# A change to a kernel

A Trainium2 kernel in raw Bass. Each change is traced through the code before it is run; then its result is given, and at the end why.

## The inputs

From the reference program:

~~~python
kernel_name = 'mk_conv_preact_d4_conv_nchw16_r4_758e38'
~~~

The reference program's inputs, by name, type and shape:

~~~text
x: float32 [8, 16, 128, 128]
L0_conv_weights: float32 [16, 16, 3, 3]
L0_conv_biases: float32 [16]
L2_conv_weight: float32 [16, 16, 3, 3]
L3_conv_K: float32 [3, 3, 16, 16]
~~~

## The kernel

This version passes the check below. Parts that the changes do not touch are left out, as marked.

~~~python
import concourse.bass as bass
import numpy as np
from concourse import mybir
from contextlib import ExitStack
B, C, H, W = 8, 16, 128, 128
G = 8
GC = C // G
EPS = 1e-5
TAPS = 3
WIN = 8
OUT_ROWS = WIN - TAPS + 1
NBLK = -(-H // OUT_ROWS)
LAST_ROW = H + 1 - WIN
OP = OUT_ROWS * C
FULL = (NBLK - 1) * OUT_ROWS
SPLIT_G = [(0, 4), (4, 4), (8, 4), (12, 4), (16, 4), (20, 2)]
NG = len(SPLIT_G)
WN = TAPS * OP
NMAT = 4
ROUNDS = C // (2 * NMAT)
NCHK = C // NMAT
STEPS = 5
# ... lines 23 to 27 left out
K_HOT = K_TAP + TAPS * OUT_ROWS
K_EDGE = K_HOT + G
K_ALL = K_EDGE + 4
def window_row(k):
    return OUT_ROWS * k - 1 if k < NBLK - 1 else LAST_ROW
# ... lines 33 to 35 left out
    row, ch = q // C, q % C
# ... lines 37 to 58 left out
    return c
def at(per, b, n=0):
    return b * per + n
def wait(eng, sem, value):
# ... lines 63 to 69 stand in the diff
    with ctx:
        def sb(name, shape, dt=f32):
            return ctx.enter_context(nc.sbuf_tensor(name, shape, dt))
        def pb(name, shape):
            return ctx.enter_context(nc.psum_tensor(name, shape, f32))
        def sem(name):
            return ctx.enter_context(nc.semaphore(name))
# ... lines 77 to 82 left out
        onehot = cst[:, K_HOT:K_HOT + G]
# ... lines 84 to 121 left out
        cA, cC, cD = Conv("A", w0), Conv("C", w2), Conv("D", w3)
        s_pad = sem("pad_C_ready")
        bias = sb("bias", [OP, 1])
        x1 = sb("x1", [H, C, W])
        x2 = sb("x2", [H, C, W])
        DN = sb("DN", [H, C, W])
        st = sb("st", [128, G, 6])
        dev = sb("dev", [128, 2, G * 2])
        tB = sb("tB", [128, 6, G])
        tC = sb("tC", [128, 6, G])
        pick = sb("pick", [128, 2, G])
        R = [[sb(f"R{s}{j}", [128, NMAT, 128]) for j in range(2)] for s in range(2)]
        V = [sb(f"V{ch}", [128, NMAT, 128]) for ch in range(NCHK)]
        U = [sb(f"U{ch}", [128, NMAT, 128]) for ch in range(NCHK)]
# ... lines 136 to 139 left out
        scl = sb("scl", [128, 4, C])
        conv_ps = [pb(f"conv_ps{i}", [128, 4, W]) for i in range(2)]
        R_ps = [pb(f"R_ps{s}", [128, NMAT, 128]) for s in range(2)]
        V_ps = [pb(f"V_ps{s}", [128, NMAT, 128]) for s in range(2)]
        win_ps = pb("win_ps", [128, 512])
        row_ps = pb("row_ps", [128, 512])
        s_x1 = sem("x1_rows_loaded")
        sB_bn, sB_sum, sB_ve, sB_sd, sB_ready = (sem(f"rows_B_{n}") for n in ("stat", "sum", "var", "sqrt", "ready"))
        sC_bn, sC_sum, sC_ve, sC_sd, sC_ready = (sem(f"rows_C_{n}") for n in ("stat", "sum", "var", "sqrt", "ready"))
        s_chainB = sem("chain_B")
        s_chainC = sem("chain_rows_C")
# ... lines 151 to 159 left out
        s_V0s = sem("V0_scaled")
        s_R0 = sem("R0_ready")
        s_Rp = sem("R_product")
        s_Vp = sem("V_product")
# ... lines 164 to 181 stand in the diff
                              x[bass.ds(b, 1), :, lo:hi, :].rearrange("b c h w -> (b h) c w"))\
                    .then_inc(cA.s_win, 16)
        def rows_from_windows(eng, b, g):
            if g == 0:
                wait(eng, s_x2, at(NCHK, b))
            eng.wait_ge(cA.s_out, at(NG, b, g + 1))
            k0, kn = SPLIT_G[g]
            for k in range(k0, k0 + kn):
                if k < NBLK - 1:
                    eng.dma_start(x1[OUT_ROWS * k:OUT_ROWS * (k + 1), :, :], cA.out[:, k, :])\
                        .then_inc(s_x1, 16)
# ... lines 193 to 208 stand in the diff
            o, w, last = cC.out, cD.win, NBLK - 1
            above = window_row(last) - OUT_ROWS * (last - 1)
            below = OUT_ROWS * last - (LAST_ROW + 1)
            sp.dma_start(w[C:C + OP, :, :], o[:, :, :]).then_inc(cD.s_win, 16)
            sp.dma_start(w[0:C, 1:last, :], o[OP - C:OP, 0:last - 1, :]).then_inc(cD.s_win, 16)
            sp.dma_start(w[0:C, last, :], o[above * C:(above + 1) * C, last - 1, :]).then_inc(cD.s_win, 16)
            sp.dma_start(w[(WIN - 1) * C:, 0:last - 1, :], o[0:C, 1:last, :]).then_inc(cD.s_win, 16)
            sp.dma_start(w[(WIN - 1) * C:, last - 1, :], o[below * C:(below + 1) * C, last, :])\
                .then_inc(cD.s_win, 16)
        def store_y(sp, b):
# ... lines 219 to 225 stand in the diff
                    if k < NBLK - 1:
                        sp.dma_start(rows(OUT_ROWS * k, OUT_ROWS * (k + 1)), cD.out[:, k, :]).then_inc(s_y, 16)
                    else:
                        first = FULL - (LAST_ROW + 1)
                        sp.dma_start(rows(FULL, H - 1), cD.out[first * C:OP - C, k, :]).then_inc(s_y, 16)
        def newton(dve, link, inv, ve, sd, t1, t2):
            link(dve.reciprocal(t1, sd))
            link(dve.tensor_tensor(t2, t1, t1, ALU.mult))
            link(dve.tensor_tensor(t2, t2, ve, ALU.mult))
            link(dve.tensor_scalar(t2, t2, -0.5, 1.5, ALU.mult, ALU.add))
            link(dve.tensor_tensor(inv, t1, t2, ALU.mult))
        class Chain:
            def __init__(self, eng, s, per, b, done=0):
                self.eng, self.s, self.per, self.b, self.n = eng, s, per, b, done
            def __call__(self, ins):
                self.n += 1
                ins.then_inc(self.s, 1)
                self.eng.wait_ge(self.s, at(self.per, self.b, self.n))
        MEAN, NEG, VE, SD, T1, T2, INV, OUTB, DEV, ADD, SPARE = 0, 1, 2, 3, 4, 5, 6, 7, 8, 10, 12
# ... lines 245 to 260 stand in the diff
            link(dve.tensor_copy(col(c, MEAN), win_ps[:, 0:1]))
            link(dve.tensor_scalar(col(c, DEV, 2), c.mv[:, :, 0], col(c, MEAN), None, ALU.subtract))
            link(dve.tensor_tensor(col(c, DEV, 2), col(c, DEV, 2), col(c, DEV, 2), ALU.mult))
            dve.tensor_tensor(col(c, DEV, 2), col(c, DEV, 2), c.mv[:, :, 1], ALU.add).then_inc(c.s_stat, 1)
            link(dve.tensor_scalar(col(c, ADD, 2), edge_drop, col(c, MEAN), None, ALU.mult))
            link(dve.tensor_scalar(col(c, NEG), col(c, MEAN), -1.0, None, ALU.mult))
            dve.tensor_scalar(c.win[:, 0, :], c.win[:, 0, :], edge_keep[:, 0:1], col(c, ADD),
                              ALU.mult, ALU.add)
            if c is cA:
                link(dve.tensor_tensor(col(c, OUTB, rows=OP), col(c, MEAN, rows=OP), bias[:, :], ALU.add))
            else:
                link(dve.tensor_copy(col(c, OUTB), col(c, MEAN)))
            dve.tensor_scalar(c.win[:, NBLK - 1, :], c.win[:, NBLK - 1, :], edge_keep[:, 1:2],
                              col(c, ADD + 1), ALU.mult, ALU.add).then_inc(c.s_fix, 1)
        def win_stats_3(dve, c, b):
            link = Chain(dve, c.s_chain, NWIN, b, 7)
            dve.wait_ge(c.s_sum, at(2, b, 2))
# ... lines 278 to 284 stand in the diff
            link(dve.tensor_copy(c.w[:, 0, :], c.scaled[:, :]))
            dve.tensor_tensor(c.w[:, 1, :], c.scaled[:, :], c.w[:, 0, :].bitcast(f32), ALU.subtract)\
                .then_inc(c.s_w, 1)
        def low_parts(dve, c, b, g):
            k0, kn = SPLIT_G[g]
            dve.wait_ge(c.s_dh, at(NG, b, g + 1))
            dve.scalar_tensor_tensor(c.d[:, 1, k0:k0 + kn, 1:W + 1], c.win[:, k0:k0 + kn, :], col(c, MEAN),
                                     c.d[:, 0, k0:k0 + kn, 1:W + 1].bitcast(f32),
                                     ALU.subtract, ALU.subtract).then_inc(c.s_dl, 1)
        def high_parts(act, c, b, g):
            k0, kn = SPLIT_G[g]
            if g == 0:
                act.wait_ge(c.s_fix, at(1, b, 1))
                wait(act, c.s_acc, at(NG, b))
                if c is cC:
                    act.wait_ge(c.s_win, at(16 * n_x2, b, 16 * n_x2))
            act.activation(c.d[:, 0, k0:k0 + kn, 1:W + 1], c.win[:, k0:k0 + kn, :], ACT.Identity,
                           bias=col(c, NEG)).then_inc(c.s_dh, 1)
        def win_mean(pe, c, b):
            pe.wait_ge(c.s_stat, at(2, b, 1))
            pe.matmul(win_ps[:, 0:1], sel_main, c.mv[:, 0, 0:1], start=True, stop=False)
            pe.matmul(win_ps[:, 0:1], sel_last, c.mv[:, 1, 0:1], start=False, stop=True).then_inc(c.s_sum, 1)
        def win_var(pe, c, b):
            pe.wait_ge(c.s_stat, at(2, b, 2))
# ... lines 309 to 320 stand in the diff
            link(dve.tensor_reduce(mean, row_ps[:, 0:2 * G].rearrange("p (g a) -> p g a", a=2), AX.X, ALU.add))
            d, sq = dev[:, 0, :], dev[:, 1, :]
            link(dve.tensor_tensor(d.rearrange("p (g a) -> p g a", a=2),
                                   halves[:, :, 1].rearrange("p (g a) -> p g a", a=2),
# ... lines 325 to 336 stand in the diff
                      st[:, :, :].rearrange("p g (a t) -> p (g a) t", t=3)[:, :, 1],
                      start=True, stop=True).then_inc(s_sum, 1)
        def row_var(pe, s_bn, s_sum, b):
# ... lines 340 to 346 stand in the diff
                pe.wait_ge(c.s_w, at(1, b, 1))
# ... lines 348 to 354 stand in the diff
            elif prev is not None:
                pe.wait_ge(prev[0].s_out, at(NG, prev[1], NG - 1 + g))
            n = 0
            for dx in range(TAPS):
                for wp, dp in ((0, 0), (0, 1), (1, 0)):
                    ins = pe.matmul(conv_ps[g % 2][0:OP, 0:kn, :], c.w[:, wp, dx * OP:(dx + 1) * OP],
                                    c.d[:, dp, k0:k0 + kn, dx:dx + W], start=n == 0, stop=n == 8)
                    n += 1
            ins.then_inc(c.s_acc, 1)
        def conv_out(act, c, b, g):
            k0, kn = SPLIT_G[g]
            act.wait_ge(c.s_acc, at(NG, b, g + 1))
            if g == 0:
                if c is cA:
                    wait(act, s_x1, at(16 * n_x1, b))
# ... lines 370 to 376 stand in the diff
                           bias=col(c, OUTB, rows=OP)).then_inc(c.s_out, 1)
        def copy_column(pool, out, in_):
            p, *n = out.shape
            ones = ones_all[0:p, 0:int(np.prod(n))]
            if len(n) == 3:
                ones = ones.rearrange("p (a k o) -> p a k o", a=n[0], o=1)
            else:
                ones = ones.unsqueeze(2)
            return pool.tensor_tensor(out, in_, ones, ALU.mult)
# ... lines 386 to 389 left out
        per_R = NCHK * (STEPS - 1)
        per_V = NCHK * (STEPS - 1)
        per_Vp = NCHK * STEPS
        T_ps = [V_ps[0], V_ps[1], conv_ps[0], conv_ps[1]]
        def n_R(r, k, s):
            return 2 * (STEPS - 1) * r + 2 * k + s + 1
        def n_Vp(r, k, s):
            return 2 * STEPS * r + 2 * k + s + 1
# ... lines 398 to 404 stand in the diff
            s = ch % 2
            if ch >= 2:
                pe.wait_ge(s_R, at(per_R, b, n_R(0, STEPS - 2, s)))
            for m in range(NMAT):
                ins = pe.matmul(R_ps[s][:, m, :], DN[:, NMAT * ch + m, :], DN[:, NMAT * ch + m, :],
                                start=True, stop=True)
            ins.then_inc(s_Gr, 1)
        def pe_norms(pe, b, prev):
            if prev:
                for g in range(NG_EARLY):
                    conv_group(pe, cC, b - 1, g, (cD, b - 2) if not isinstance(b, int) or b >= 2 else (cA, b))
            wait(pe, s_x2, at(NCHK, b))
            for ch in range(NCHK):
# ... lines 418 to 424 stand in the diff
                    ins = pe.transpose(T_ps[ch][:, m, :], DN[:, NMAT * ch + m, :], ident)
                ins.then_inc(s_T, 1)
            pe_gram(pe, b, 0)
# ... lines 428 to 432 left out
                .then_inc(s_nT, 1)
            if prev:
                conv_group(pe, cC, b - 1, NG_EARLY + 1, None, True)
# ... lines 436 to 441 stand in the diff
                Rk = R[s][(k + r) % 2]
                if k == 0:
                    pe.wait_ge(s_R0, at(NCHK, b, ch + 1))
                    pe.wait_ge(s_V0, at(NCHK, b, ch + 1))
                    if r > 0:
                        pe.wait_ge(s_x2, at(NCHK, b, ch - 1))
                else:
                    pe.wait_ge(s_R, at(per_R, b, n_R(r, k - 1, s)))
                if k < STEPS - 1:
                    for m in range(NMAT):
                        ins = pe.matmul(R_ps[s][:, m, :], Rk[:, m, :], Rk[:, m, :], start=True, stop=True)
# ... lines 453 to 457 left out
                for m in range(NMAT):
                    ins = pe.matmul(V_ps[s][:, m, :], Rk[:, m, :], V[ch][:, m, :], start=True, stop=True)
                ins.then_inc(s_Vp, 1)
        def pe_cycle(pe, i, prev, nxt, nxt2):
            pe_norms(pe, i, prev)
            if nxt:
# ... lines 464 to 494 stand in the diff
                conv_group(pe, cC, i, g, (cD, i - 1))
            win_mean(pe, cD, i)
            win_var(pe, cD, i)
            for g in range(NG):
                conv_group(pe, cD, i, g, (cC, i))
        def act_sqrt(act, s_ve, s_sd, out, in_, b):
            act.wait_ge(s_ve, at(1, b, 1))
            act.activation(out, in_, ACT.Sqrt).then_inc(s_sd, 1)
        def act_norms(act, b, prev):
# ... lines 504 to 506 left out
            for ch in (0, 1, 2, 3):
                act.wait_ge(s_T, at(NCHK, b, ch + 1))
                act.activation(V[ch][:, :, :], T_ps[ch][:, :, :], ACT.Copy).then_inc(s_V0, 1)
# ... lines 510 to 565 stand in the diff
                conv_out(act, cC, i, g)
            win_sqrt(act, cD, i)
            for g in range(NG):
                high_parts(act, cD, i, g)
            for g in range(NG):
# ... lines 571 to 577 stand in the diff
                dve.wait_ge(s_DN, at(NCHK, b, ch + 1))
                dve.tensor_reduce(sums[:, 0, NMAT * ch:NMAT * (ch + 1)], DN[:, NMAT * ch:NMAT * (ch + 1), :],
                                  AX.X, ALU.add, apply_absolute_value=True)
            for ch in range(NCHK):
                dve.wait_ge(s_V0, at(NCHK, b, ch + 1))
                ins = dve.tensor_reduce(sums[:, 1, NMAT * ch:NMAT * (ch + 1)], V[ch][:, :, :],
# ... lines 584 to 594 left out
            ins = dve.tensor_tensor(scl[:, 3, :].rearrange("p (g a) -> p g a", a=GC),
# ... lines 596 to 598 left out
        def dve_R0(dve, b, ch):
            s = ch % 2
            dve.wait_ge(s_Gr, at(NCHK, b, ch + 1))
            if ch >= 2:
                dve.wait_ge(s_Vp, at(per_Vp, b, n_Vp(0, STEPS - 2, s)))
            for m in range(NMAT):
                ins = dve.scalar_tensor_tensor(R[s][ch // 2][:, m, :], R_ps[s][:, m, :],
# ... lines 606 to 686 stand in the diff
            pool.wait_ge(sB_bn, at(2, b, 2))
            wait(pool, s_x2, at(NCHK, b))
            for ch in range(NCHK):
                gs = slice(ch * NMAT // GC, (ch + 1) * NMAT // GC)
                pool.tensor_tensor(
                    DN[:, NMAT * ch:NMAT * (ch + 1), :].rearrange("p (g a) w -> p g (a w)", a=GC),
# ... lines 693 to 698 stand in the diff
                pool.tensor_tensor(U[ch][:, :, :], V[ch][:, :, :],
                                   scl[:, 3, NMAT * ch:NMAT * (ch + 1)].unsqueeze(2)
# ... lines 701 to 719 stand in the diff
            cycle(eng, 1, True, True, True)
            with eng.Fori(2, B - 2) as i:
                cycle(eng, i, True, True, True)
# ... lines 723 to 725 left out
        def _(sp):
            sp.dma_start(cst[:, :], consts).then_inc(s_cst, 16)
            for j in range(OUT_ROWS):
                sp.dma_start(bias[j * C:(j + 1) * C, :], b0.rearrange("(c a) -> c a", a=1)).then_inc(s_wld, 16)
# ... lines 730 to 750 stand in the diff
        @block.scalar
        def _(act):
            win_sqrt(act, cA, 0)
            for g in range(NG):
# ... lines 755 to 761 stand in the diff
        @block.vector
        def _(dve):
            for c in (cA, cD):
                dve.memset(c.win[:, 0, :], 0.0)
                ins = dve.memset(c.win[:, NBLK - 1, :], 0.0)
# ... lines 767 to 773 left out
            for c in (cA, cC, cD):
                base = c.base[:, :].rearrange("p (x r c) -> p x r c", x=TAPS, r=OUT_ROWS)
                tmp = c.scaled[:, :].rearrange("p (x r c) -> p x r c", x=TAPS, r=OUT_ROWS)
                for dy in range(TAPS):
                    dve.tensor_tensor(
# ... lines 779 to 781 left out
                        ALU.mult).then_inc(s_toep, 1)
                    n += 1
                    dve.wait_ge(s_toep, n)
                    if dy:
# ... lines 786 to 798 stand in the diff
        def _(pe):
            pe.wait_ge(s_cst, 16)
            pe.wait_ge(s_init, 7)
# ... lines 802 to 809 left out
def kernel(x, L0_conv_weights, L0_conv_biases, L2_conv_weight, L3_conv_K):
# ... lines 811 to 816 left out
        "w0": taps(np.transpose(np.asarray(L0_conv_weights), (1, 2, 3, 0))),
        "b0": np.ascontiguousarray(L0_conv_biases),
        "w2": taps(np.transpose(np.asarray(L2_conv_weight)[:, :, ::-1, ::-1], (1, 2, 3, 0))),
        "w3": taps(np.asarray(L3_conv_K).reshape(C, TAPS, TAPS, C)),
        "consts": shape_constants(),
    }
    nc = bacc.Bacc("TRN2", target_bir_lowering=False, num_devices=1)
# ... lines 824 to 829 stand in the diff
~~~

## The check

Each version is built for the chip and then run in the instruction-level simulator with its race detector on. The run must end, and the outputs must be finite and agree with the reference within bounds. A version can fail by a data race, a semaphore race, a deadlock, NaN or inf, wrong values, a read of memory that it has not written, or a refusal by the build. The simulator fills memory that was never written with NaN and refuses most reads of bytes that still belong to an earlier tile. The race detector takes semaphore waits and drains, with what follows from them, as order. Queue order serves between TensorE's matmuls and transposes, except in the row-tile case below; on another engine it does not order a compute instruction's write after an earlier compute instruction's read, whatever the distance. It also counts as data races, when nothing orders them, two engines on one PSUM bank and 32-partition quadrant, reads included; two matmuls from different row tiles of one tiling mode into one bank and quadrant; and two Pool instructions in which different Q7 cores both read or both write the same 16 partitions, the cores being counted from each operand's start partition. A wait on an engine's compute instruction covers its earlier compute instructions. Most reads of SBUF or PSUM bytes last written under another tensor's name are refused, padding included.

## Change 1, to the kernel above

~~~diff
--- before.py
+++ after.py
@@ -63,7 +63,7 @@
     if isinstance(value, int) and value <= 0:
         return
     eng.wait_ge(sem, value)
-def build(nc, x, w0, b0, w2, w3, consts, y):
+def build(nc, x, w0, b0, w2, w3, consts, y, rows_dram):
     f32, f32r = mybir.dt.float32, mybir.dt.float32r
     ALU, ACT, AX = mybir.AluOpType, mybir.ActivationFunctionType, mybir.AxisListType
     ctx = ExitStack()
@@ -164,18 +164,22 @@
         s_R = sem("R_ready")
         s_V = sem("V_ready")
         s_U = sem("U_ready")
+        s_xs = sem("x2_stored")
         s_x2 = sem("x2_ready")
         s_ycol = sem("y_column_ready")
         s_y = sem("y_stored")
+        s_yrow = sem("y_last_row_stored")
         block = ctx.enter_context(nc.Block())
         n_x = NBLK
         n_x1 = NBLK
-        n_x2 = NBLK + 2
+        n_xs = NCHK + 2
+        n_x2 = NG + 1
         n_x3 = 5
-        n_y = NBLK + 1
-        def load_x(eng, b):
-            wait(eng, cA.s_dl, at(NG, b))
-            for k in range(NBLK):
+        n_y = NBLK
+        def load_x(eng, b, g):
+            wait(eng, cA.s_dl, at(NG, b - 1, g + 1))
+            k0, kn = SPLIT_G[g]
+            for k in range(k0, k0 + kn):
                 h0 = window_row(k)
                 lo, hi = max(h0, 0), min(h0 + WIN, H)
                 eng.dma_start(cA.win[(lo - h0) * C:(hi - h0) * C, k, :],
@@ -193,16 +197,28 @@
                 else:
                     first = FULL - (LAST_ROW + 1)
                     eng.dma_start(x1[FULL:H, :, :], cA.out[first * C:OP, k, :]).then_inc(s_x1, 16)
-        def windows_from_rows(sp, b):
-            wait(sp, cC.s_dl, at(NG, b))
+        def store_x2(sp, b, ch):
+            if ch == 0:
+                wait(sp, cC.s_win, at(16 * n_x2, b))
+            sp.wait_ge(s_x2, at(NCHK, b, ch + 1))
+            cs = slice(NMAT * ch, NMAT * (ch + 1))
+            sp.dma_start(rows_dram[1:H + 1, cs, :], x2[:, cs, :]).then_inc(s_xs, 16)
+        def store_x2_edges(sp, b):
             sp.wait_ge(s_x2, at(NCHK, b, NCHK))
-            for k in range(NBLK):
-                h0 = window_row(k)
-                lo, hi = max(h0, 0), min(h0 + WIN, H)
-                sp.dma_start(cC.win[(lo - h0) * C:(hi - h0) * C, k, :], x2[lo:hi, :, :])\
-                    .then_inc(cC.s_win, 16)
-            sp.dma_start(cC.win[0:C, 0, :], x2[H - 1:H, :, :]).then_inc(cC.s_win, 16)
-            sp.dma_start(cC.win[(WIN - 1) * C:, NBLK - 1, :], x2[0:1, :, :]).then_inc(cC.s_win, 16)
+            sp.dma_start(rows_dram[0:1, :, :], x2[H - 1:H, :, :]).then_inc(s_xs, 16)
+            sp.dma_start(rows_dram[H + 1:H + 2, :, :], x2[0:1, :, :]).then_inc(s_xs, 16)
+        def load_x2(sp, b, g):
+            if g == 0:
+                wait(sp, cC.s_dl, at(NG, b))
+                sp.wait_ge(s_xs, at(16 * n_xs, b, 16 * n_xs))
+            k0, kn = SPLIT_G[g]
+            regular = min(kn, NBLK - 1 - k0)
+            def windows(first_row, n):
+                return bass.AP(tensor=rows_dram.tensor, offset=rows_dram.offset + first_row * C * W,
+                               ap=[[W, WIN * C], [OUT_ROWS * C * W, n], [1, W]])
+            sp.dma_start(cC.win[:, k0:k0 + regular, :], windows(OUT_ROWS * k0, regular)).then_inc(cC.s_win, 16)
+            if regular < kn:
+                sp.dma_start(cC.win[:, NBLK - 1:NBLK, :], windows(LAST_ROW + 1, 1)).then_inc(cC.s_win, 16)
         def windows_from_windows(sp, b):
             sp.wait_ge(cC.s_out, at(NG, b, NG))
             wait(sp, cD.s_dl, at(NG, b))
@@ -219,7 +235,7 @@
             def rows(lo, hi):
                 return y[bass.ds(b, 1), :, lo:hi, :].rearrange("b c h w -> (b h) c w")
             wait(sp, s_ycol, at(1, b, 1))
-            sp.dma_start(rows(H - 1, H), cC.out[OP - C:OP, NBLK - 1, :]).then_inc(s_y, 16)
+            sp.dma_start(rows(H - 1, H), cC.out[OP - C:OP, NBLK - 1, :]).then_inc(s_yrow, 16)
             for g, (k0, kn) in enumerate(SPLIT_G):
                 wait(sp, cD.s_out, at(NG, b, g + 1))
                 for k in reversed(range(k0, k0 + kn)):
@@ -245,16 +261,19 @@
         def col(c, j, n=1, rows=128):
             return c.col[0:rows, j:j + n]
         NWIN = 1 + 6 + 5 + 2
-        def win_stats_1(dve, c, b):
-            link = Chain(dve, c.s_chain, NWIN, b)
-            dve.wait_ge(c.s_win, at(16 * (n_x if c is cA else n_x3), b, 16 * (n_x if c is cA else n_x3)))
-            for j in range(NBLK // 3):
-                dve.bn_stats(c.bn[:, j, :], c.win[:, 3 * j:3 * j + 3, :])
-            link(dve.bn_stats(c.bn[:, NBLK // 3, :], c.win[:, NBLK - 1, :]))
-            dve.memset(col(c, SPARE), 0.0)
-            dve.bn_aggr(c.mv[:, 0, :], c.bn[:, 0:NBLK // 3, :])
-            dve.bn_aggr(c.mv[:, 1, :], c.bn[:, NBLK // 3, :]).then_inc(c.s_stat, 1)
-            return link
+        def win_stats_1(dve, c, b, *parts):
+            n, last = (n_x if c is cA else n_x3), NBLK // 3
+            for part in parts:
+                if part == 0:
+                    dve.wait_ge(c.s_win, at(16 * n, b, 16 * n))
+                for j in (range(3), range(3, 6), range(6, last))[part]:
+                    dve.bn_stats(c.bn[:, j, :], c.win[:, 3 * j:3 * j + 3, :])
+                if part == 2:
+                    link = Chain(dve, c.s_chain, NWIN, b)
+                    link(dve.bn_stats(c.bn[:, last, :], c.win[:, NBLK - 1, :]))
+                    dve.memset(col(c, SPARE), 0.0)
+                    dve.bn_aggr(c.mv[:, 0, :], c.bn[:, 0:last, :])
+                    dve.bn_aggr(c.mv[:, 1, :], c.bn[:, last, :]).then_inc(c.s_stat, 1)
         def win_stats_2(dve, c, b):
             link = Chain(dve, c.s_chain, NWIN, b, 1)
             dve.wait_ge(c.s_sum, at(2, b, 1))
@@ -278,7 +297,8 @@
             dve.tensor_scalar(col(c, VE), win_ps[:, 1:2], EPS, None, ALU.add).then_inc(c.s_ve, 1)
             dve.wait_ge(c.s_sd, at(1, b, 1))
             newton(dve, link, col(c, INV), col(c, VE), col(c, SD), col(c, T1), col(c, T2))
-            conv_weights(dve, link, c, b, col(c, INV))
+        def win_weights(dve, c, b):
+            conv_weights(dve, Chain(dve, c.s_chain, NWIN, b, 12), c, b, col(c, INV))
         def conv_weights(dve, link, c, b, inv):
             wait(dve, c.s_acc, at(NG, b))
             link(dve.scalar_tensor_tensor(c.scaled[:, :], c.base[:, :], inv, residual, ALU.mult, ALU.add))
@@ -309,12 +329,12 @@
             pe.matmul(win_ps[:, 1:2], sel_main, col(c, DEV), start=True, stop=False)
             pe.matmul(win_ps[:, 1:2], sel_last, col(c, DEV + 1), start=False, stop=True).then_inc(c.s_sum, 1)
         NROW = 4 + 5
-        def row_stats(dve, rows, s_bn, s_sum, s_ve, s_sd, chain, per, t, b):
-            link = Chain(dve, chain, per, b)
-            mean, inv, ve, sd, t1, t2 = (t[:, j, :] for j in range(6))
+        def row_stats_1(dve, rows, s_bn):
             for g in range(G):
                 ins = dve.bn_stats(st[:, g, :], rows[:, GC * g:GC * (g + 1), :])
             ins.then_inc(s_bn, 1)
+        def row_stats_2(dve, link, s_bn, s_sum, t, b):
+            mean = t[:, 0, :]
             halves = st[:, :, :].rearrange("p g (a t) -> p (g a) t", t=3)
             dve.wait_ge(s_bn, at(2, b, 1))
             dve.wait_ge(s_sum, at(2, b, 1))
@@ -325,12 +345,14 @@
                                    mean.unsqueeze(2).broadcast_to([128, G, 2]), ALU.subtract))
             link(dve.scalar_tensor_tensor(sq, d, float(GC * W // 2), d, ALU.mult, ALU.mult))
             dve.tensor_tensor(sq, sq, halves[:, :, 2], ALU.add).then_inc(s_bn, 1)
+        def row_stats_3(dve, link, s_sum, s_ve, t, b):
             dve.wait_ge(s_sum, at(2, b, 2))
-            link(dve.tensor_reduce(t1, row_ps[:, 2 * G:4 * G].rearrange("p (g a) -> p g a", a=2), AX.X, ALU.add))
-            dve.tensor_scalar(ve, t1, EPS, None, ALU.add).then_inc(s_ve, 1)
+            link(dve.tensor_reduce(t[:, 4, :], row_ps[:, 2 * G:4 * G].rearrange("p (g a) -> p g a", a=2),
+                                   AX.X, ALU.add))
+            dve.tensor_scalar(t[:, 2, :], t[:, 4, :], EPS, None, ALU.add).then_inc(s_ve, 1)
+        def row_stats_4(dve, link, s_sd, t, b):
             dve.wait_ge(s_sd, at(1, b, 1))
-            newton(dve, link, inv, ve, sd, t1, t2)
-            return link
+            newton(dve, link, t[:, 1, :], t[:, 2, :], t[:, 3, :], t[:, 4, :], t[:, 5, :])
         def row_mean(pe, s_bn, s_sum, b):
             pe.wait_ge(s_bn, at(2, b, 1))
             pe.matmul(row_ps[:, 0:2 * G], ones_mean[:, :],
@@ -340,7 +362,7 @@
             pe.wait_ge(s_bn, at(2, b, 2))
             pe.matmul(row_ps[:, 2 * G:4 * G], ones_var[:, :], dev[:, 1, :], start=True, stop=True)\
                 .then_inc(s_sum, 1)
-        NG_EARLY = 4
+        NG_EARLY = 3
         def conv_group(pe, c, b, g, prev, beside=False):
             k0, kn = SPLIT_G[g]
             if g == 0:
@@ -348,7 +370,7 @@
             pe.wait_ge(c.s_dl, at(NG, b, g + 1))
             if c is cC:
                 pe.wait_ge(s_pad, at(NG, b, g + 1))
-            if c is cC and g >= NG_EARLY and beside:
+            if beside and g < NG_EARLY + 2:
                 pe.wait_ge(s_V0, at(NCHK, b + 1, 2 + g % 2 + 1))
             elif g >= 2:
                 pe.wait_ge(c.s_out, at(NG, b, g - 1))
@@ -370,7 +392,8 @@
                 if c is cC:
                     wait(act, cD.s_win, at(16 * n_x3, b))
                     wait(act, s_ycol, at(1, b))
-                if c is cC or c is cD:
+                    wait(act, s_yrow, at(16, b))
+                if c is cD:
                     wait(act, s_y, at(16 * n_y, b))
             wn = W - 1 if c is cD else W
             act.activation(c.out[:, k0:k0 + kn, 0:wn], conv_ps[g % 2][0:OP, 0:kn, 0:wn], ACT.Identity,
@@ -398,7 +421,15 @@
         def sp_cycle(sp, i, prev, nxt, nxt2):
             if prev:
                 windows_from_windows(sp, i - 1)
-            windows_from_rows(sp, i)
+            for ch in range(NCHK):
+                store_x2(sp, i, ch)
+            store_x2_edges(sp, i)
+            for g in range(NG):
+                if nxt:
+                    rows_from_windows(sp, i + 1, g)
+                if g < NG // 2:
+                    load_x2(sp, i, 2 * g)
+                    load_x2(sp, i, 2 * g + 1)
             if prev:
                 store_y(sp, i - 1)
         def pe_gram(pe, b, ch):
@@ -418,7 +449,7 @@
                 pe.wait_ge(s_DN, at(NCHK, b, ch + 1))
                 if ch >= 2:
                     if prev:
-                        pe.wait_ge(cC.s_out, at(NG, b - 1, NG_EARLY - 2 + ch - 1))
+                        pe.wait_ge(cC.s_out, at(NG, b - 1, NG_EARLY - (NG_EARLY - 1 - ch) % 2))
                     else:
                         pe.wait_ge(cA.s_out, at(NG, b, NG))
                 for m in range(NMAT):
@@ -436,6 +467,8 @@
             pe.wait_ge(s_dg, at(1, b, 1))
             pe.matmul(row_ps[:, 256:256 + 2 * C], ones_all[0:2 * C, :], diag[:, :], start=True, stop=True)\
                 .then_inc(s_nB, 1)
+            if prev:
+                conv_group(pe, cC, b - 1, NG_EARLY + 2, None, True)
         def pe_step(pe, b, r, k):
             for s in range(2):
                 ch = 2 * r + s
@@ -464,31 +497,31 @@
                 win_mean(pe, cA, i + 1)
             for k in range(STEPS):
                 pe_step(pe, i, 0, k)
-                if nxt and k == 0:
+                if nxt and k == 1:
                     win_var(pe, cA, i + 1)
-                if prev and k == 3:
-                    win_mean(pe, cD, i - 1)
             for k in range(STEPS):
                 pe_step(pe, i, 1, k)
-                if prev and k == 0:
-                    win_var(pe, cD, i - 1)
+                if prev and k == 2:
+                    win_mean(pe, cD, i - 1)
             before = (cC, i - 1) if prev else (cA, i)
             for g in range(NG):
                 if nxt:
                     conv_group(pe, cA, i + 1, g, before)
-                if g == 1:
+                if prev and g == 0:
+                    win_var(pe, cD, i - 1)
+                if g == 2:
                     row_mean(pe, sC_bn, sC_sum, i)
-                if g == 2:
+                if g == 4:
                     row_var(pe, sC_bn, sC_sum, i)
             if nxt:
                 before = (cA, i + 1)
             for g in range(NG):
                 if prev:
                     conv_group(pe, cD, i - 1, g, before)
-                if nxt and g == 3:
+                if nxt and g == NG - 2:
                     row_mean(pe, sB_bn, sB_sum, i + 1)
-                if nxt and g == 4:
-                    row_var(pe, sB_bn, sB_sum, i + 1)
+            if nxt:
+                row_var(pe, sB_bn, sB_sum, i + 1)
         def pe_end(pe):
             i = B - 1
             for g in range(NG):
@@ -510,56 +543,42 @@
             if prev:
                 for g in range(NG_EARLY, NG):
                     conv_out(act, cC, b - 1, g)
-        def act_step(act, b, r, k):
-            for s in range(2):
-                act.wait_ge(s_Rp, at(per_R, b, n_R(r, k, s)))
-                if k > 0:
-                    act.wait_ge(s_Vp, at(per_Vp, b, n_Vp(r, k - 1, s)))
-                act.activation(R[s][(k + 1 + r) % 2][:, :, :], R_ps[s][:, :, :], ACT.Copy).then_inc(s_R, 1)
+        def act_step(act, b, r, k, s):
+            act.wait_ge(s_Rp, at(per_R, b, n_R(r, k, s)))
+            if k > 0:
+                act.wait_ge(s_Vp, at(per_Vp, b, n_Vp(r, k - 1, s)))
+            act.activation(R[s][(k + 1 + r) % 2][:, :, :], R_ps[s][:, :, :], ACT.Copy).then_inc(s_R, 1)
         def win_sqrt(act, c, b):
             act_sqrt(act, c.s_ve, c.s_sd, col(c, SD), col(c, VE), b)
         def act_cycle(act, i, prev, nxt, nxt2):
             act_norms(act, i, prev)
             for k in range(STEPS - 1):
-                act_step(act, i, 0, k)
+                act_step(act, i, 0, k, 0)
+                act_step(act, i, 0, k, 1)
                 if nxt:
-                    if k == 0:
-                        win_sqrt(act, cA, i + 1)
                     if k >= 1:
                         high_parts(act, cA, i + 1, k - 1)
+                    if k == 2:
+                        win_sqrt(act, cA, i + 1)
             for k in range(STEPS - 1):
-                act_step(act, i, 1, k)
-                if prev and k == 0:
-                    win_sqrt(act, cD, i - 1)
-                if nxt and k >= 1:
-                    high_parts(act, cA, i + 1, k + 2)
-            if not nxt:
-                act_sqrt(act, sC_ve, sC_sd, tC[:, 3, :], tC[:, 2, :], i)
+                act_step(act, i, 1, k, 0)
+                act_step(act, i, 1, k, 1)
+                if nxt and k < 3:
+                    high_parts(act, cA, i + 1, k + 3)
             for g in range(NG):
                 if prev:
                     high_parts(act, cD, i - 1, g)
+                if g == 1 and prev:
+                    win_sqrt(act, cD, i - 1)
                 if nxt:
                     conv_out(act, cA, i + 1, g)
-                    if g > 0:
-                        rows_from_windows(act, i + 1, g - 1)
-                    if g == 2:
-                        act_sqrt(act, sC_ve, sC_sd, tC[:, 3, :], tC[:, 2, :], i)
-            if nxt:
-                rows_from_windows(act, i + 1, NG - 1)
-            for g in range(NG):
+            act_sqrt(act, sC_ve, sC_sd, tC[:, 3, :], tC[:, 2, :], i)
+            for g in range(NG):
+                high_parts(act, cC, i, g)
+                if nxt and g == NG - 1:
+                    act_sqrt(act, sB_ve, sB_sd, tB[:, 3, :], tB[:, 2, :], i + 1)
                 if prev:
                     conv_out(act, cD, i - 1, g)
-                if g == 2:
-                    high_parts(act, cC, i, 0)
-                if g == 3:
-                    high_parts(act, cC, i, 1)
-                    high_parts(act, cC, i, 2)
-                if g == 4:
-                    if nxt:
-                        act_sqrt(act, sB_ve, sB_sd, tB[:, 3, :], tB[:, 2, :], i + 1)
-                    high_parts(act, cC, i, 3)
-            high_parts(act, cC, i, 4)
-            high_parts(act, cC, i, 5)
         def act_end(act):
             i = B - 1
             for g in range(NG):
@@ -571,7 +590,7 @@
                 conv_out(act, cD, i, g)
         NROW_B = NROW + 1
         perB = NROW_B + 6
-        perRC = NROW + 4 + 2
+        perRC = NROW + 7
         def dve_norms(dve, b):
             link = Chain(dve, s_chainB, perB, b, NROW_B)
             for ch in range(NCHK):
@@ -606,81 +625,114 @@
                                                scl[:, 2, NMAT * ch + m:NMAT * ch + m + 1], ident,
                                                ALU.mult, ALU.add)
             ins.then_inc(s_R0, 1)
-        def dve_step(dve, b, r, k):
-            for s in range(2):
-                ch = 2 * r + s
-                if k == STEPS - 1 and r + 1 < ROUNDS:
-                    dve_R0(dve, b, ch + 2)
-                dve.wait_ge(s_Vp, at(per_Vp, b, n_Vp(r, k, s)))
-                if k == 0:
-                    dve.wait_ge(s_V0s, at(NCHK, b, ch + 1))
-                    for m in range(NMAT):
-                        ins = dve.scalar_tensor_tensor(V[ch][:, m, :], V_ps[s][:, m, :],
-                                                       scl[:, 3, NMAT * ch + m:NMAT * ch + m + 1],
-                                                       U[ch][:, m, :], ALU.mult, ALU.add)
-                    ins.then_inc(s_V, 1)
-                elif k < STEPS - 1:
-                    dve.wait_ge(s_V, at(per_V, b, n_R(r, k - 1, s)))
-                    dve.tensor_tensor(V[ch][:, :, :], V_ps[s][:, :, :], V[ch][:, :, :], ALU.add)\
-                        .then_inc(s_V, 1)
-                else:
-                    dve.wait_ge(s_U, at(NCHK, b, ch + 1))
-                    if ch == 0:
-                        wait(dve, cC.s_win, at(16 * n_x2, b))
-                    dve.tensor_tensor(x2[:, NMAT * ch:NMAT * (ch + 1), :], V_ps[s][:, :, :],
-                                      U[ch][:, :, :], ALU.add).then_inc(s_x2, 1)
-        def dve_rows_B(dve, b):
-            dve.wait_ge(s_x1, at(16 * n_x1, b, 16 * n_x1))
-            link = row_stats(dve, x1, sB_bn, sB_sum, sB_ve, sB_sd, s_chainB, perB, tB, b)
+        def dve_step(dve, b, r, k, s):
+            ch = 2 * r + s
+            dve.wait_ge(s_Vp, at(per_Vp, b, n_Vp(r, k, s)))
+            if k == 0:
+                dve.wait_ge(s_V0s, at(NCHK, b, ch + 1))
+                for m in range(NMAT):
+                    ins = dve.scalar_tensor_tensor(V[ch][:, m, :], V_ps[s][:, m, :],
+                                                   scl[:, 3, NMAT * ch + m:NMAT * ch + m + 1],
+                                                   U[ch][:, m, :], ALU.mult, ALU.add)
+                ins.then_inc(s_V, 1)
+            elif k < STEPS - 1:
+                dve.wait_ge(s_V, at(per_V, b, n_R(r, k - 1, s)))
+                dve.tensor_tensor(V[ch][:, :, :], V_ps[s][:, :, :], V[ch][:, :, :], ALU.add).then_inc(s_V, 1)
+            else:
+                dve.wait_ge(s_U, at(NCHK, b, ch + 1))
+                if ch == 0:
+                    wait(dve, s_xs, at(16 * n_xs, b))
+                dve.tensor_tensor(x2[:, NMAT * ch:NMAT * (ch + 1), :], V_ps[s][:, :, :],
+                                  U[ch][:, :, :], ALU.add).then_inc(s_x2, 1)
+        def dve_rows_C_mean(dve, link, b):
+            row_stats_2(dve, link, sC_bn, sC_sum, tC, b)
+            link(dve.tensor_tensor(pick[:, 0, :], tC[:, 0, :], onehot, ALU.mult))
+            link(dve.tensor_reduce(col(cC, MEAN), pick[:, 0, :], AX.X, ALU.add))
+            dve.tensor_scalar(col(cC, NEG), col(cC, MEAN), -1.0, None, ALU.mult).then_inc(cC.s_fix, 1)
+            link(dve.tensor_copy(col(cC, OUTB), col(cC, MEAN)))
+        def dve_rows_C_weights(dve, link, b):
+            row_stats_4(dve, link, sC_sd, tC, b)
+            link(dve.tensor_tensor(pick[:, 1, :], tC[:, 1, :], onehot, ALU.mult))
+            link(dve.tensor_reduce(col(cC, INV), pick[:, 1, :], AX.X, ALU.add))
+            conv_weights(dve, link, cC, b, col(cC, INV))
+            assert link.n == perRC, link.n
+        def dve_rows_B_end(dve, link, b):
+            row_stats_4(dve, link, sB_sd, tB, b)
             link(dve.tensor_tensor(tB[:, 4, :], tB[:, 2, :], tB[:, 1, :], ALU.mult))
             assert link.n == NROW_B, link.n
-        def dve_rows_C(dve, b):
-            dve.wait_ge(s_x2, at(NCHK, b, NCHK))
-            link = row_stats(dve, x2, sC_bn, sC_sum, sC_ve, sC_sd, s_chainC, perRC, tC, b)
-            link(dve.tensor_tensor(pick[:, :, :], tC[:, 0:2, :],
-                                   onehot.unsqueeze(1).broadcast_to([128, 2, G]), ALU.mult))
-            link(dve.tensor_reduce(col(cC, MEAN), pick[:, 0, :], AX.X, ALU.add))
-            link(dve.tensor_reduce(col(cC, INV), pick[:, 1, :], AX.X, ALU.add))
-            link(dve.tensor_copy(col(cC, OUTB), col(cC, MEAN)))
-            dve.tensor_scalar(col(cC, NEG), col(cC, MEAN), -1.0, None, ALU.mult).then_inc(cC.s_fix, 1)
-            conv_weights(dve, link, cC, b, col(cC, INV))
-            assert link.n == perRC, link.n
         def dve_cycle(dve, i, prev, nxt, nxt2):
             dve_norms(dve, i)
             dve_R0(dve, i, 0)
             dve_R0(dve, i, 1)
+            for k in range(STEPS - 1):
+                dve_step(dve, i, 0, k, 0)
+                if nxt and k == 1:
+                    win_stats_2(dve, cA, i + 1)
+                if nxt and k == 2:
+                    low_parts(dve, cA, i + 1, 0)
+                if nxt and k == 3:
+                    win_weights(dve, cA, i + 1)
+                dve_step(dve, i, 0, k, 1)
+                if nxt and k == 2:
+                    win_stats_3(dve, cA, i + 1)
+                if nxt and k == 3:
+                    low_parts(dve, cA, i + 1, 1)
+            for s in range(2):
+                dve_R0(dve, i, 2 + s)
+                dve_step(dve, i, 0, STEPS - 1, s)
+            for k in range(STEPS):
+                dve_step(dve, i, 1, k, 0)
+                if prev and k == 1:
+                    win_stats_1(dve, cD, i - 1, 0)
+                if prev and k == 2:
+                    win_stats_1(dve, cD, i - 1, 2)
+                if prev and k == 3:
+                    win_stats_2(dve, cD, i - 1)
+                dve_step(dve, i, 1, k, 1)
+                if nxt and k == 0:
+                    low_parts(dve, cA, i + 1, 2)
+                if prev and k == 1:
+                    win_stats_1(dve, cD, i - 1, 1)
+                if nxt and k == 2:
+                    low_parts(dve, cA, i + 1, 3)
+            def low(c, b, there, *groups):
+                for g in groups:
+                    if there:
+                        low_parts(dve, c, b, g)
+            low(cA, i + 1, nxt, 4, 5)
+            row_stats_1(dve, x2, sC_bn)
+            link = Chain(dve, s_chainC, perRC, i)
+            low(cD, i - 1, prev, 0)
+            if prev:
+                win_stats_3(dve, cD, i - 1)
+                win_weights(dve, cD, i - 1)
+            dve_rows_C_mean(dve, link, i)
+            low(cD, i - 1, prev, 1, 2)
+            row_stats_3(dve, link, sC_sum, sC_ve, tC, i)
+            low(cD, i - 1, prev, 3, 4)
+            dve_rows_C_weights(dve, link, i)
+            low(cD, i - 1, prev, 5)
+            if nxt2:
+                win_stats_1(dve, cA, i + 2, 0, 1, 2)
+            low(cC, i, True, 0, 1, 2)
             if nxt:
-                win_stats_2(dve, cA, i + 1)
-            for k in range(STEPS):
-                dve_step(dve, i, 0, k)
-                if nxt and k == 0:
-                    win_stats_3(dve, cA, i + 1)
-                if prev and k == 2:
-                    win_stats_1(dve, cD, i - 1)
-                if nxt and k in (1, 3):
-                    low_parts(dve, cA, i + 1, (k - 1) // 2)
-            if prev:
-                win_stats_2(dve, cD, i - 1)
-            for k in range(STEPS):
-                dve_step(dve, i, 1, k)
-                if prev and k == 0:
-                    win_stats_3(dve, cD, i - 1)
-                if nxt and k >= 1:
-                    low_parts(dve, cA, i + 1, k + 1)
-            dve_rows_C(dve, i)
-            if prev:
-                for g in range(NG):
-                    low_parts(dve, cD, i - 1, g)
+                dve.wait_ge(s_x1, at(16 * n_x1, i + 1, 16 * n_x1))
+                row_stats_1(dve, x1, sB_bn)
+            low(cC, i, True, 3)
             if nxt:
-                dve_rows_B(dve, i + 1)
-            for g in range(NG):
-                low_parts(dve, cC, i, g)
-            if nxt2:
-                win_stats_1(dve, cA, i + 2)
+                link = Chain(dve, s_chainB, perB, i + 1)
+                row_stats_2(dve, link, sB_bn, sB_sum, tB, i + 1)
+            low(cC, i, True, 4)
+            if nxt:
+                row_stats_3(dve, link, sB_sum, sB_ve, tB, i + 1)
+            low(cC, i, True, 5)
+            if nxt:
+                dve_rows_B_end(dve, link, i + 1)
         def dve_end(dve):
-            win_stats_1(dve, cD, B - 1)
+            win_stats_1(dve, cD, B - 1, 0, 1, 2)
             win_stats_2(dve, cD, B - 1)
             win_stats_3(dve, cD, B - 1)
+            win_weights(dve, cD, B - 1)
             for g in range(NG):
                 low_parts(dve, cD, B - 1, g)
         def pool_DN(pool, b):
@@ -693,6 +745,17 @@
                     x1[:, NMAT * ch:NMAT * (ch + 1), :].rearrange("p (g a) w -> p g (a w)", a=GC),
                     tB[:, 0, gs].unsqueeze(2).broadcast_to([128, NMAT // GC, GC * W]),
                     ALU.subtract).then_inc(s_DN, 1)
+        def pool_pads(pool, b, *groups):
+            for g in groups:
+                k0, kn = SPLIT_G[g]
+                pool.wait_ge(cC.s_dl, at(NG, b, g + 1))
+                d = cC.d[:, :, k0:k0 + kn, :]
+                copy_column(pool, d[:, :, :, 0:1], d[:, :, :, W:W + 1].bitcast(f32))
+                copy_column(pool, d[:, :, :, W + 1:W + 2], d[:, :, :, 1:2].bitcast(f32)).then_inc(s_pad, 1)
+        def pool_add(pool, b, ch):
+            pool.wait_ge(s_V, at(per_V, b, n_R(ch // 2, STEPS - 2, ch % 2)))
+            pool.tensor_tensor(U[ch][:, :, :], V[ch][:, :, :], x1[:, NMAT * ch:NMAT * (ch + 1), :],
+                               ALU.add).then_inc(s_U, 1)
         def pool_cycle(pool, i, prev, nxt, nxt2):
             for ch in range(NCHK):
                 pool.wait_ge(s_R0, at(NCHK, i, 1))
@@ -701,19 +764,20 @@
                                    .broadcast_to([128, NMAT, 128]), ALU.mult).then_inc(s_V0s, 1)
             if prev:
                 y_column(pool, i - 1)
-            for ch in range(NCHK):
-                pool.wait_ge(s_V, at(per_V, i, n_R(ch // 2, STEPS - 2, ch % 2)))
-                pool.tensor_tensor(U[ch][:, :, :], V[ch][:, :, :], x1[:, NMAT * ch:NMAT * (ch + 1), :],
-                                   ALU.add).then_inc(s_U, 1)
+            pool_add(pool, i, 0)
+            pool_add(pool, i, 1)
             if nxt2:
-                load_x(pool, i + 2)
+                for g in range(3):
+                    load_x(pool, i + 2, g)
+            pool_add(pool, i, 2)
+            pool_add(pool, i, 3)
+            if nxt2:
+                for g in range(3, NG):
+                    load_x(pool, i + 2, g)
+            pool_pads(pool, i, 0, 1, 2)
             if nxt:
                 pool_DN(pool, i + 1)
-            for g, (k0, kn) in enumerate(SPLIT_G):
-                pool.wait_ge(cC.s_dl, at(NG, i, g + 1))
-                d = cC.d[:, :, k0:k0 + kn, :]
-                copy_column(pool, d[:, :, :, 0:1], d[:, :, :, W:W + 1].bitcast(f32))
-                copy_column(pool, d[:, :, :, W + 1:W + 2], d[:, :, :, 1:2].bitcast(f32)).then_inc(s_pad, 1)
+            pool_pads(pool, i, 3, 4, 5)
         n_wld = 3 * WIN + OUT_ROWS
         def cycles(eng, cycle):
             cycle(eng, 0, False, True, True)
@@ -730,21 +794,26 @@
             for c in (cA, cC, cD):
                 for j in range(WIN):
                     sp.dma_start(c.compact[j * C:(j + 1) * C, :, :, :], c.weights).then_inc(s_wld, 16)
+            for g in range(NG):
+                rows_from_windows(sp, 0, g)
             cycles(sp, sp_cycle)
             windows_from_windows(sp, B - 1)
             store_y(sp, B - 1)
             sp.wait_ge(s_y, 16 * n_y * B)
+            sp.wait_ge(s_yrow, 16 * B)
         @block.gpsimd
         def _(pool):
             pool.wait_ge(s_zero, 1)
-            load_x(pool, 0)
+            for g in range(NG):
+                load_x(pool, 0, g)
             pool.memset(ones_mean[:, :], 1.0 / (GC * W)).then_inc(s_init, 1)
             pool.memset(ones_var[:, :], 1.0 / (GC * H * W)).then_inc(s_init, 1)
             pool.memset(ones_all[:, :], 1.0).then_inc(s_init, 1)
             for c in (cA, cD):
                 pool.memset(c.d[:, :, :, 0:1].bitcast(f32), 0.0).then_inc(s_init, 1)
                 pool.memset(c.d[:, :, :, W + 1:W + 2].bitcast(f32), 0.0).then_inc(s_init, 1)
-            load_x(pool, 1)
+            for g in range(NG):
+                load_x(pool, 1, g)
             pool_DN(pool, 0)
             cycles(pool, pool_cycle)
             y_column(pool, B - 1)
@@ -755,7 +824,6 @@
                 high_parts(act, cA, 0, g)
             for g in range(NG):
                 conv_out(act, cA, 0, g)
-                rows_from_windows(act, 0, g)
             act_sqrt(act, sB_ve, sB_sd, tB[:, 3, :], tB[:, 2, :], 0)
             cycles(act, act_cycle)
             act_end(act)
@@ -786,13 +854,19 @@
                         dve.tensor_tensor(base, base, tmp, ALU.add).then_inc(s_toep, 1)
                         n += 1
                         dve.wait_ge(s_toep, n)
-            win_stats_1(dve, cA, 0)
+            win_stats_1(dve, cA, 0, 0, 1, 2)
             win_stats_2(dve, cA, 0)
             win_stats_3(dve, cA, 0)
+            win_weights(dve, cA, 0)
             for g in range(NG):
                 low_parts(dve, cA, 0, g)
-            dve_rows_B(dve, 0)
-            win_stats_1(dve, cA, 1)
+            dve.wait_ge(s_x1, 16 * n_x1)
+            row_stats_1(dve, x1, sB_bn)
+            link = Chain(dve, s_chainB, perB, 0)
+            row_stats_2(dve, link, sB_bn, sB_sum, tB, 0)
+            row_stats_3(dve, link, sB_sum, sB_ve, tB, 0)
+            dve_rows_B_end(dve, link, 0)
+            win_stats_1(dve, cA, 1, 0, 1, 2)
             cycles(dve, dve_cycle)
             dve_end(dve)
         @block.tensor
@@ -824,6 +898,7 @@
     args = [nc.dram_tensor(n, a.shape, mybir.dt.from_np(a.dtype), kind="ExternalInput").ap()
             for n, a in arrays.items()]
     y = nc.dram_tensor("y", (B, C, H, W), mybir.dt.float32, kind="ExternalOutput").ap()
-    build(nc, *args, y)
+    rows_dram = nc.dram_tensor("rows_dram", (H + 2, C, W), mybir.dt.float32, kind="Internal").ap()
+    build(nc, *args, y, rows_dram)
     r = run_bass_kernel_spmd(nc, [arrays], core_ids=[0])
     return r.results[0]["y"]
~~~

### Trace

1. Hunks in order.
 - `build` gains `rows_dram`, an Internal DRAM tensor (130, 16, 128).
 - Semaphores `s_xs`, `s_yrow` are new. `n_xs`=6, `n_x2`=7, `n_y`=22.
 - `load_x` runs per group; `windows_from_rows` becomes `store_x2`, `store_x2_edges`, `load_x2` through DRAM.
 - The last y row goes to `s_yrow`.
 - `win_stats_1` is cut in parts, `win_weights` leaves `win_stats_3`, and `row_stats` is cut in four.
 - `NG_EARLY` goes 4 to 3, with new `conv_ps` waits and a third group beside the norms.
 - `conv_out` of cC drops `s_y` for `s_yrow`.
 - The SP, PE, ACT, DVE and Pool cycles are reordered; `perRC` becomes 16.
 - `dve_rows_C` and `dve_rows_B`, with their opening waits, are dissolved. Prologue and tail follow.

2. DRAM windows. Row r of x2 sits at DRAM row r+1, row 0 holds x2[127] and row 129 holds x2[0]. `windows(0, 4)` reads 128 partitions of step W, that is 8 rows × 16 channels, so block 0 is rows -1..6. The last uses `LAST_ROW + 1` = 122, rows 122..129. For g=5, k0=20, `regular` = min(2, 1) = 1. The loads number 6+1 = 7 = `n_x2`; the stores 4+2 = 6 = `n_xs`. The right bytes arrive.

3. Are stores and loads of `rows_dram` ordered? Loads of b follow `sp.wait_ge(s_xs, at(16 * n_xs, b, 16 * n_xs))`, the full count. Stores of b at ch 0 follow `wait(sp, cC.s_win, at(16 * n_x2, b))`, all loads of b-1. The DVE overwrite of x2 follows `wait(dve, s_xs, at(16 * n_xs, b))`. The full-count waits are what the Trainium skill's DMA page demands, since queue order does not order dependent DMAs. `cC.win` is rewritten after `cC.s_dl` of the earlier image, and each low part follows its high part, so both readers are finished.

4. `conv_ps` with three early groups: groups 0, 1, 2 take banks 0, 1, 0. `NG_EARLY - (NG_EARLY - 1 - ch) % 2` gives 3 for ch 2 (group 2, bank 0) and 2 for ch 3 (group 1, bank 1). Beside groups: 3 waits `s_V0` count 4 (bank 1 held T_ps[3]), 4 waits count 3 (bank 0), and 5 takes the `elif` with `c.s_out` count 4, group 3's evacuation. The next cA groups wait cC counts 5 and 6. Those banks are handed over properly. The call for group 3 lies in left-out lines.

5. Chains. Windows: 1, then 6 to 7, Newton 5 to 12, weights 2 to 14 = `NWIN`; `win_weights` begins at 12. Rows C: 3 + 3 (pick, MEAN, OUTB) + 1 + 5 + 2 + 2 = 16 = 9+7. Rows B: 3+1+5+1 = 10. Both assertions hold.

6. Deadlock around the window statistics. For cA: PE runs `win_var` after step (0,1); DVE reaches `win_stats_2` after its (0,1,0). ACT's `high_parts` 0 comes at k=1 once `s_fix` is set, before DVE's low part at k=2. DVE's `win_stats_3` at k=2 waits on ACT's sqrt, behind ACT step (0,2), which PE feeds without needing that DVE call. For cD: `win_mean` follows PE step (1,2), and DVE part 2 follows its (1,2,0). `win_var` after cA group 0 lets ACT's sqrt at g=1 finish before cA group 3 needs output 2. No cycle.

7. Deadlock around rows B. ACT's sB sqrt stands at g=5 before `conv_out(cD, 5)`. It needs `row_var`, behind PE's cD group 5, which of ACT's outputs needs only `cD.s_out` count 4; ACT has done groups 0..4. `row_mean` after group 4 needs count 3. This closes. SP reaches all loads of x2 after cA outputs 0..2, which ACT gives before its cC high parts.

8. Pool. Loads of groups 0..2 wait cA low parts 0..2; the third is at DVE (1,0), before `pool_add` 2 is needed at (1,4). Loads 3..5 wait low parts 4..6 by count, after the x2 sums, whose U parts are already added. `s_win` is waited only at full totals, so the split introduces no ambiguous threshold.

9. Dropping `s_y` from cC: does `y_column` still wait before writing beside an unfinished store? Its body is in left-out lines, so this stays undecided. The row store itself is covered by `wait(act, s_yrow, at(16, b))`.

10. Removed waits. The old `dve_rows_B` began with the `s_x1` wait; the new code repeats it before `row_stats_1(dve, x1, sB_bn)`. The old `dve_rows_C` began with `dve.wait_ge(s_x2, at(NCHK, b, NCHK))`. The new text is `low(cA, i + 1, nxt, 4, 5)` followed by `row_stats_1(dve, x2, sC_bn)`, and `row_stats_1` begins straight with `dve.bn_stats(st[:, g, :], rows[:, GC * g:GC * (g + 1), :])`. Who orders x2?

11. Writers: `dve_step(1, 4, 0)` writes channels 8..11 and `dve_step(1, 4, 1)` writes 12..15, each incrementing `s_x2`. Readers: g=4,5 read 8..11 and g=6,7 read 12..15, on the same engine.
 Waits between the second writer and the reads in cycle 0: `low_parts` 4 and 5 wait `cA.s_dh` counts 5 and 6. ACT issues those high parts at r=1, k=1 and k=2, before its step k=3, hence upstream of the final V product and of x2. They depend on no x2 write. In the last cycle `nxt` is false and not even they stand there. SP, Pool and PE wait on `s_x2`, but nothing returns from them to DVE before the read.
 So the read after write rests on DVE queue order alone. The Trainium skill's VectorE page says the drain does not make a same-engine read after write safe and calls for a semaphore. It also reports that one intervening op removed the stale read on silicon, so values may well be right here; the race check counts waits and drains.

12. Other shared data: st is rewritten for B after DVE waited `sC_sum` count 2, which follows both its own reads and PE's. `row_ps` and `win_ps` pass back through `s_bn` and `s_stat`. OUTB of cC is rewritten after `cD.s_win`, which follows all cC outputs. No second fault shows.

13. Weighing: the missing order on x2 exists on every schedule, first in cycle 0, with no deadlock ahead of it. The forecast is a data race on x2 between the final DVE add and `bn_stats`. The doubt is whether the detector grants same-engine read after write at a distance of several instructions; if it does, the version would likely pass.

Verdict before the run: it fails with a data race (chance of passing: 33 in 100).

### Result

The version failed with a data race.

~~~text
RaceCondition: Single-core race (core 0)
READ(x2) without proper synchronization with prior op WRITE(x2) which is DVE instruction #169, but this READ is only synchronized with DVE instructions through #168.
Prior Instruction I-2237 : DVE TensorTensor wait:S[U_ready]>=3 out=[dt.float32@x2_set+1024:[[2048, 128], [1, 512]]] in=[dt.float32@V_ps0_set:[[512, 128], [1, 512]], dt.float32@U2_set:[[512, 128], [1, 512]]] op=AluOpType.add  update:S[x2_ready]++1
Current Instruction I-2249 : DVE BNStats out=[dt.float32@st_set+24:[[48, 128], [1, 6]]] in=[dt.float32@x2_set+1024:[[2048, 128], [1, 256]]] 
~~~

## Trying a fix

Step 11 found it: DVE instruction #169, the `x2_ready` add at `x2_set+1024`, writes channels 8..11, and `bn_stats` at `st_set+24` is g=4, covered only through #168. The repair is to wait on `s_x2` for all four parts before the first read; the other `row_stats_1` calls already follow an `s_x1` wait.

~~~diff
--- before.py
+++ after.py
@@ -701,4 +701,5 @@
                         low_parts(dve, c, b, g)
             low(cA, i + 1, nxt, 4, 5)
+            dve.wait_ge(s_x2, at(NCHK, i, NCHK))
             row_stats_1(dve, x2, sC_bn)
             link = Chain(dve, s_chainC, perRC, i)
~~~

The count `NCHK * i + NCHK` is reached only by the add for channels 12..15, and covers the one for 8..11. Both stand earlier in the DVE queue, so the wait adds no cycle and changes no chain count. The main risk is a hidden fault: the left-out body of `y_column` may have relied on the `s_y` wait that `conv_out` of cC lost, and the many reordered waits ran only up to this read. A pass is likelier. Chance of passing: 86 in 100.

The patched version passed the check.

The patched version passed, so the wait before `row_stats_1` cures the race; it was not run on a chip. Order was missing only for g=4..7: "before the first read" is more than a repair has to supply, since count 4 before g=4 would do. The forecast's doubt about `y_column` guessed at left-out lines; the pass shows no race there.

## Why change 1 failed

Queue order on DVE does not order a read after a write: the Trainium skill's VectorE page says so, and the run's message names such a pair, the `x2` add and the `bn_stats` behind it. In the passing kernel, the wait on `s_x2` that opened `dve_rows_C` supplied the order. That page also measured that one intervening DVE op removes the stale read. Several intervene here, so a chip would likely read right values (not run); the objection is the checker's.

The trace in hindsight. Steps 10 and 11 decided it.

Step 11, "nothing returns from them to DVE before the read", is false for `s_x2` counts 1 and 2: PE waits on them at r=1, k=0 and DVE then waits on `s_Vp`. It holds for counts 3 and 4. Step 11, "They depend on no x2 write", is false in the same way: ACT issues high parts 4 and 5 after its round-1 steps, whose `s_Rp` products come behind that PE wait for counts 1 and 2. So step 11's "rests on DVE queue order alone" is false for g=0..3 and holds for g=4..7.

Step 8, "after the x2 sums", is false for count 4: `low_parts(dve, cA, i + 1, 3)` stands at k=2, before the round-1 sums.

The result settles step 13's doubt: distance between DVE instructions grants no order. Step 9 on `y_column` and step 4's group 3 rested on left-out lines; the patched version keeps both and ran clean.

To carry over. When a helper that opened with a semaphore wait is split into parts, check that every access which the removed wait ordered is still ordered, by that wait or by another, even when writer and reader share the Vector engine.
